# A change to a kernel

A Trainium2 kernel in raw Bass. Each change is traced through the code before it is run; then its result is given, and at the end why.

## The inputs

From the reference program:

~~~python
kernel_name = 'mk_seq_preln_d2_jaxref_r8_7f65f9'
~~~

The reference program's inputs, by name, type and shape:

~~~text
L0_attn_x: float32 [4, 512, 128]
L0_attn_time_decay: float32 [128]
L0_attn_time_first: float32 [128]
L0_attn_time_shift: float32 [1, 1, 128]
L0_attn_Wk: float32 [128, 128]
L0_attn_Wv: float32 [128, 128]
L0_attn_Wr: float32 [128, 128]
L0_attn_Wck: float32 [512, 128]
L0_attn_Wcv: float32 [128, 512]
L0_attn_Wcr: float32 [128, 128]
L0_attn_ln1_w: float32 [128]
L0_attn_ln1_b: float32 [128]
L0_attn_ln2_w: float32 [128]
L0_attn_ln2_b: float32 [128]
L0_ffn_gate_w: float32 [8, 128]
L0_ffn_gate_b: float32 [8]
L0_ffn_w1: float32 [8, 256, 128]
L0_ffn_b1: float32 [8, 256]
L0_ffn_w3: float32 [8, 256, 128]
L0_ffn_b3: float32 [8, 256]
L0_ffn_w2: float32 [8, 128, 128]
L0_ffn_b2: float32 [8, 128]
L0_ffn_sw1: float32 [256, 128]
L0_ffn_sb1: float32 [256]
L0_ffn_sw3: float32 [256, 128]
L0_ffn_sb3: float32 [256]
L0_ffn_sw2: float32 [128, 128]
L0_ffn_sb2: float32 [128]
L1_attn_ln1_g: float32 [128]
L1_attn_ln1_b: float32 [128]
L1_attn_w_qkv: float32 [128, 384]
L1_attn_alpha_head: float32 [16]
L1_attn_w_out: float32 [128, 128]
L1_attn_ln2_g: float32 [128]
L1_attn_ln2_b: float32 [128]
L1_attn_w1: float32 [128, 1024]
L1_attn_b1: float32 [1024]
L1_attn_w2: float32 [1024, 128]
L1_attn_b2: float32 [128]
L1_attn_alpha: float32 []
L1_ffn_router_w: float32 [16, 128]
L1_ffn_router_bias: float32 [16]
L1_ffn_up_proj: float32 [16, 128, 64]
L1_ffn_gate_proj: float32 [16, 128, 64]
L1_ffn_down_proj: float32 [16, 64, 128]
L1_ffn_sh_gate: float32 [128, 128]
L1_ffn_sh_up: float32 [128, 128]
L1_ffn_sh_down: float32 [128, 128]
~~~

## The kernel

This version passes the check below. Parts that the changes do not touch are left out, as marked.

~~~python
from contextlib import ExitStack
import concourse.bass as bass
from concourse import mybir
F32 = mybir.dt.float32
ACT = mybir.ActivationFunctionType
ALU = mybir.AluOpType
AX = mybir.AxisListType.X
P = 128
B, T = 4, 512
N = B * T
NT = N // P
QT = T // P
EPS = 1e-5
EB, ED = 8, 16
UNITS = 9
RING = 3
HEADS, DK, TOPK = 16, 8, 64
HG = 4
NI = HEADS // HG * B
SCALE = DK ** -0.5
# ... lines 21 to 30 stand in the diff
NCOLS = C_MB1 + HID // P
class Marks:
    def __init__(self, engine, sem):
        self.engine, self.sem, self.k = engine, sem, 0
    def clear(self):
        self.engine.sem_clear(self.sem)
        self.k = 0
    def mark(self, ins):
        ins.then_inc(self.sem, 1)
        self.k += 1
        return self.k
    def need(self, k):
        self.engine.wait_ge(self.sem, k)
    def link(self, ins):
        self.need(self.mark(ins))
class Chain:
    def __init__(self, engine, sem):
        self.engine, self.sem, self.base, self.k = engine, sem, 0, 0
# ... lines 49 to 54 left out
    def leave(self, per, total):
        assert self.k == per, self.k
        self.base, self.k = total, 0
    @property
    def total(self):
# ... lines 60 to 66 stand in the diff
            return ctx.enter_context(nc.sbuf_tensor(name, shape, F32))
        sems = {}
        def S(name):
            if name not in sems:
                sems[name] = ctx.enter_context(nc.semaphore(name))
            return sems[name]
        bank = [ctx.enter_context(nc.psum_tensor(f"bank{i}", [P, 512], F32)) for i in range(8)]
        SLOT = B * (T + 1)
        NSLOT = 17
        arena = sb("arena", [P, NSLOT * SLOT])
        def flat(n, w=N):
            return arena[:, n * SLOT:n * SLOT + w]
# ... lines 79 to 82 left out
        cols = sb("cols", [P, NCOLS])
        rows = sb("rows", [P, EB + ED + NG * 2 * G])
        cst = sb("cst", [P, cst_d.shape[1]])
        ident = cst[:, 0:P]
# ... lines 87 to 90 left out
        ytok = sb("ytok", [P, NT, P])
        feat = sb("feat", [P, N])
        stats = sb("stats", [P, NT, 6])
        mv = sb("mv", [P, NT, 2])
        rstd = sb("rstd", [P, 2, NT])
        shiftc = sb("shiftc", [P, 4])
        small = sb("small", [P, 8, NT])
        rt = sb("rt", [P, EB + ED])
        b2 = sb("b2", [EB + 1, P])
# ... lines 100 to 104 left out
        wck = flat(WA)[:, 4 * P:8 * P]
        wcv = flat(WA)[:, 8 * P:12 * P]
        htok = flat(0).rearrange("p (t c) -> p t c", t=NT)
        htok_b = htok_c = flat(12).rearrange("p (t c) -> p t c", t=NT)
        htok_d = flat(3).rearrange("p (t c) -> p t c", t=NT)
# ... lines 110 to 119 stand in the diff
        assert 5 * G * T <= 11 * SLOT
        work = [temp(13, n) for n in range(4)]
        slow = temp(16, 3)
        junk = [temp(14, n) for n in range(4)]
        cstc = sb("cstc", [P, P + HEADS + WIN + 1])
# ... lines 125 to 131 stand in the diff
        ksum = sb("ksum", [P, B])
        rmax = sb("rmax", [P, 2, G])
        nmax = sb("nmax", [P, 2, G])
        nthr = sb("nthr", [P, 2, G])
# ... lines 136 to 143 stand in the diff
        flags = sb("flags", [1, G + 1])
        block = ctx.enter_context(nc.Block())
        WU = {"B": (wb_d, 5 * P + 5), "D": (wd_d, 3 * P + 1)}
        @block.sync
        def _(sp):
            sp.dma_start(cst[:, :], cst_d).then_inc(S("ld_const"), 16)
            sp.dma_start(cols[:, :], cols_d).then_inc(S("ld_const"), 16)
            sp.dma_start(rows[:, :], rows_d).then_inc(S("ld_const"), 16)
            for b in range(B):
                sp.dma_start(xres[:, QT * b:QT * (b + 1), :], x_d[b]).then_inc(S(f"ld_x{b}"), 16)
            sp.dma_start(flat(WA)[:, 0:12 * P], wa_d).then_inc(S("ld_wa"), 16)
            sp.dma_start(rt[:, :], rt_d).then_inc(S("ld_b"), 16)
            sp.dma_start(b2[:, :], b2_d).then_inc(S("ld_b"), 16)
            def moe_weights(tag, free):
                src, w = WU[tag]
                for u in range(RING):
                    sp.dma_start(flat(u)[:, 0:w], src[u]).then_inc(S(f"{tag}_w{u}"), 16)
                with sp.Fori(1, UNITS // RING) as i:
                    for u in range(RING):
                        sp.wait_ge(S(f"{tag}_down"), i * (RING * B) - (RING * B) + B * (u + 1))
                        sp.dma_start(flat(u)[:, 0:w],
                                     src[bass.ds(i * RING + u, 1), :, :].rearrange("a p n -> p (a n)")
                                     ).then_inc(S(f"{tag}_w{u}"), 16)
            sp.wait_ge(S("A_out"), B)
            moe_weights("B", None)
            sp.wait_ge(S("B_out"), B)
            sp.dma_start(wqkv, wqkv_d).then_inc(S("ld_qkv"), 16)
            sp.dma_start(cstc[:, :], cstc_d).then_inc(S("ld_qkv"), 16)
            for n, (src, ready) in enumerate(((qc, "C_q"), (kc_, "C_kc"))):
                sp.wait_ge(S(ready), B)
                for g in range(HG):
                    sp.dma_start(qk_scr[n, B * g:B * (g + 1)].rearrange("b r t -> r b t"),
                                 src[32 * g:32 * g + 32, :].rearrange("p (b t) -> p b t", b=B)
                                 ).then_inc(S("C_qkout"), 16)
            sp.wait_ge(S("C_qkout"), 16 * 2 * HG)
            def load_qk(i, dyn):
                for n, dst in enumerate((q_cur, k_cur)):
                    for h in range(HG):
                        if dyn:
                            src = qk_scr[n][bass.ds(i, 1), DK * h:DK * (h + 1), :].rearrange("a r t -> (a r) t")
# ... lines 184 to 212 stand in the diff
            sp.wait_ge(S("C_out"), B)
            moe_weights("D", None)
            for b in range(B):
                sp.wait_ge(S("D_out"), b + 1)
                sp.dma_start(out_d[b], xres[:, QT * b:QT * (b + 1), :]).then_inc(S("stored"), 16)
            sp.wait_ge(S("stored"), 16 * B)
        @block.gpsimd
        def _(gp):
            def masks(tag, rows_n, at, cwT):
                gp.wait_ge(S(f"{tag}_cwT"), B)
                def unit(i, u, first):
                    gp.wait_ge(S(f"{tag}_w{u}"), i * 16 + 16)
                    gp.sem_inc(S("gp_passed"), 1)
                    for c in range(B):
                        if not (first and u == 0 and c < 2):
                            k = i * (RING * B) + (B * u + c)
                            gp.wait_ge(S(f"{tag}_bc"), k - 1)
                            gp.sem_inc(S("gp_passed"), 1)
                        gp.tensor_scalar(temp(4, c % 2)[0:rows_n, :], cwT[0:rows_n, c * T:(c + 1) * T],
                                         flat(u)[0:rows_n, at:at + 1], None, ALU.mult).then_inc(S(f"{tag}_msk"), 1)
                for u in range(RING):
                    unit(0, u, True)
                with gp.Fori(1, UNITS // RING) as i:
                    for u in range(RING):
# ... lines 237 to 252 stand in the diff
                last = None
                for j in range(G + 1):
                    if j < G:
                        gp.tensor_scalar(prob[s][:, j, :], prob[s][:, j, :], cc[:, s, j:j + 1], 1.0, ALU.mult, ALU.mult)
                        new = me.mark(gp.tensor_scalar(sparse[:, j, :], sparse[:, j, :], cc[:, s, G + j:G + j + 1],
                                                       1.0, ALU.mult, ALU.mult))
                    if j:
                        me.need(last)
                        gp.tensor_tensor(sparse[:, j - 1, :], sparse[:, j - 1, :], prob[s][:, j - 1, :],
                                         ALU.add).then_inc(S("C_mix"), 1)
                    last = new
# ... lines 264 to 270 stand in the diff
            body(NI)
            masks("D", ED + 1, 3 * P, flat(3))
        @block.scalar
        def _(act):
            def ln(tag, dst, w=None, b=None):
                act.wait_ge(S("ln_var"), int(tag[2]))
                act.activation(rstd[:, :, :], rstd[:, :, :], ACT.Sqrt).then_inc(S("ln_std"), 1)
                for c in range(B):
                    act.wait_ge(S("ln_T"), ln_count(tag, c))
                    if w is None:
                        act.activation(dst[:, c * T:(c + 1) * T], bank[c][:, :], ACT.Copy).then_inc(S("ln_F"), 1)
                    else:
                        act.activation(dst[:, c * T:(c + 1) * T], bank[c][:, :], ACT.Identity,
                                       bias=b, scale=w).then_inc(S("ln_F"), 1)
            def chunk(n, c):
                return flat(n)[:, c * T:(c + 1) * T]
            act.wait_ge(S("ld_const"), 48)
            ln("ln1", feat, col("ln1w"), col("ln1b"))
            for c in range(B):
                act.wait_ge(S("A_kv"), c + 1)
                act.activation(chunk(1, c), bank[c][:, :], ACT.Copy).then_inc(S("A_kvs"), 1)
                act.activation(chunk(2, c), bank[4 + c][:, :], ACT.Copy).then_inc(S("A_kvs"), 1)
# ... lines 293 to 302 left out
            for s in range(B * 4):
# ... lines 304 to 306 left out
                act.activation(temp(4, s % 4), bank[4 + s % 2][:, :], ACT.Relu).then_inc(S("A_rl"), 1)
            def route(tag, ln_tag, ne):
                act.wait_ge(S(f"{tag}_ex"), 1)
                act.activation(flat(5)[:, 0:NT * ne], flat(5)[:, 0:NT * ne], ACT.Exp).then_inc(S(f"{tag}_exp"), 1)
                for c in range(B):
                    act.wait_ge(S(f"{tag}_cwTp"), c + 1)
                    act.activation(flat(3)[0:ne + 1, c * T:(c + 1) * T], bank[4 + c][0:ne + 1, :],
                                   ACT.Copy).then_inc(S(f"{tag}_cwT"), 1)
            def acc_out(tag):
                for c in range(B):
                    act.wait_ge(S(f"{tag}_acc"), 1)
                    act.activation(chunk(8, c), bank[c][:, :], ACT.Copy).then_inc(S(f"{tag}_accs"), 1)
            ln("ln3", feat)
            route("B", "ln3", EB)
            def unit_b(i, u, first):
                for c in range(B):
                    k = i * (RING * B) + (B * u + c)
                    def bias(n):
                        return flat(u)[:, 5 * P + n:5 * P + n + 1]
                    act.wait_ge(S("B_h1e"), k + 1)
                    act.activation(temp(5, c % 2), bank[4 + (5 * c) % 4][:, :], ACT.Identity,
                                   bias=bias(0)).then_inc(S("B_t1"), 1)
                    act.wait_ge(S("B_h1o"), k + 1)
                    act.activation(temp(5, 2 + c % 2), bank[4 + (5 * c + 2) % 4][:, :], ACT.Identity,
                                   bias=bias(1)).then_inc(S("B_t2"), 1)
# ... lines 332 to 342 left out
            for c in range(B):
                act.wait_ge(S("C_pq"), c + 1)
                act.activation(chunk(13, c), bank[4 + c][:, :], ACT.Copy).then_inc(S("C_q"), 1)
            for c in range(B):
                act.wait_ge(S("C_pk"), c + 1)
                act.activation(chunk(14, c), bank[c][:, :], ACT.Identity,
                               accum_out=ksum[:, c:c + 1]).then_inc(S("C_k"), 1)
            va = v_all.rearrange("p (g t c) -> p g t c", g=HG, t=NT)
            for t in range(NT):
                act.wait_ge(S("C_v"), t + 1)
                act.activation(va[:, :, t, :], bank[4 + t % 4][:, 0:P].rearrange("p (g c) -> p g c", g=HG),
                               ACT.Copy).then_inc(S("C_vs"), 1)
            for c in range(B):
                act.wait_ge(S("C_kT"), c + 1)
                act.activation(chunk(0, c), bank[c][:, :], ACT.Copy).then_inc(S("C_ktok"), 1)
            act.wait_ge(S("C_var"), 1)
            sv = sig_all[:, :].rearrange("p (g b h q) -> p g b h q", g=HG, b=B, h=HG)
            for c in range(B):
                for q in range(QT):
                    src = bank[6][:, (c * QT + q) * HEADS:(c * QT + q + 1) * HEADS]
                    ins = act.activation(sv[:, :, c, :, q], src.rearrange("p (g h) -> p g h", g=HG), ACT.Sqrt)
# ... lines 364 to 379 stand in the diff
                act.activation(prob[s][:, j, :], score[s][:, j, :], ACT.Exp, bias=nmax[:, s, j:j + 1],
# ... lines 381 to 430 stand in the diff
            ln("ln5", feat, col("aln2g"), col("aln2b"))
            for c in range(B):
                for j in range(HID // P):
                    s = c * (HID // P) + j
                    act.wait_ge(S("C_h"), s + 1)
                    if s >= 4:
                        act.wait_ge(S("C_dn"), s - 3)
                    act.activation(temp(2, s % 4), bank[4 + s % 2][:, :], ACT.Gelu,
                                   bias=cols[:, C_MB1 + j:C_MB1 + j + 1]).then_inc(S("C_gl"), 1)
                act.wait_ge(S("C_dn"), (c + 1) * (HID // P))
                act.activation(chunk(12, c), bank[c][:, :], ACT.Identity, bias=col("mb2")).then_inc(S("C_mo"), 1)
            ln("ln6", feat)
            route("D", "ln6", ED)
            def unit_d(i, u, first):
                for c in range(B):
                    k = i * (RING * B) + (B * u + c)
                    act.wait_ge(S("D_g"), k + 1)
                    act.activation(temp(5, c % 2), bank[4 + (3 * c) % 4][:, :], ACT.Silu).then_inc(S("D_sil"), 1)
# ... lines 449 to 455 left out
        def _(dve):
            link = Chain(dve, S("dve_self"))
            v = nc.vector
            def ln(tag, src, dst, double, dst_y=None):
                for t in range(NT):
                    if tag == "ln1" and t % QT == 0:
                        dve.wait_ge(S(f"ld_x{t // QT}"), 16)
# ... lines 463 to 468 left out
                v.tensor_scalar(rstd[:, 1, :], mv[:, :, 1], 1.0 + EPS, EPS * EPS, ALU.mult,
                                ALU.add).then_inc(S("ln_var"), 1)
# ... lines 471 to 483 left out
            def chunk(n, c):
                return flat(n)[:, c * T:(c + 1) * T]
# ... lines 486 to 497 left out
            for c in range(B):
# ... lines 499 to 502 left out
                v.scalar_tensor_tensor(chunk(X_, c)[:, 1:T], h[:, 0:T - 1], shiftc[:, 1:2],
                                       chunk(TMP, c)[:, 1:T], ALU.mult, ALU.add).then_inc(S("A_xxx"), 1)
# ... lines 505 to 513 left out
            v.scalar_tensor_tensor(bt(E2), bt(K_), col("u"), bt(MX), ALU.add, ALU.subtract).then_inc(S("A_e2x"), 1)
# ... lines 515 to 539 left out
            for c in range(B):
                dve.wait_ge(S("A_zT"), c + 1)
                ins = v.tensor_tensor(tok(ytok, c), tok(ytok, c), bank[c][:, :], ALU.add)
# ... lines 543 to 545 left out
            for c in range(B):
# ... lines 547 to 551 left out
                v.scalar_tensor_tensor(chunk(X_, c)[:, 1:T], h[:, 0:T - 1], ts,
                                       chunk(TMP, c)[:, 1:T], ALU.mult, ALU.add).then_inc(S("A_xx2"), 1)
            dve.wait_ge(S("A_rcs"), B)
            for c in range(B):
                for j in range(4):
# ... lines 557 to 560 left out
                    v.tensor_tensor(temp(5, s % 4), temp(4, s % 4), temp(4, s % 4), ALU.mult).then_inc(S("A_sq"), 1)
                dve.wait_ge(S("A_vv"), 4 * (c + 1))
                v.tensor_tensor(chunk(7, c), chunk(3, c), bank[6 + c % 2][:, :], ALU.mult).then_inc(S("A_vz"), 1)
            for c in range(B):
                dve.wait_ge(S("A_vT"), c + 1)
                ins = v.tensor_tensor(tok(xres, c), tok(xres, c), bank[c][:, :], ALU.add)
                ins.then_inc(S("A_out"), 1)
            dve.wait_ge(S("A_out"), B)
            def route(tag, ne, soft):
# ... lines 570 to 577 left out
                logits, bias = bank[4][:, 0:NT * ne].rearrange("p (t e) -> p t e", e=ne), \
# ... lines 579 to 607 left out
                else:
                    v.tensor_tensor(flat(EX)[:, 0:NT], small[:, 3, :], small[:, 2, :],
                                    ALU.subtract)
                    v.memset(flat(EX)[:, NT:NT * ne], 0.0).then_inc(S(f"{tag}_ex"), 1)
# ... lines 612 to 618 left out
                    v.tensor_tensor(cw[:, :, 0:ne], e3(OH), e3(OH + 2), ALU.add).then_inc(S(f"{tag}_cw"), 1)
            def add_back(tag):
                for c in range(B):
                    dve.wait_ge(S(f"{tag}_oT"), c + 1)
                    v.tensor_tensor(tok(xres, c), tok(xres, c), bank[4 + c][:, :], ALU.add).then_inc(S(f"{tag}_out"), 1)
# ... lines 624 to 626 left out
            def unit_b(i, u, first):
                for c in range(B):
                    k = i * (RING * B) + (B * u + c)
                    def bias(n):
# ... lines 631 to 635 left out
                    v.tensor_scalar(temp(6, 2 + c % 2), temp(7, c % 2), 7.0, None, ALU.min).then_inc(S("B_g"), 1)
                    dve.wait_ge(S("B_h3o"), k + 1)
                    dve.wait_ge(S("B_t2"), k + 1)
                    v.scalar_tensor_tensor(temp(7, 2 + c % 2), bank[4 + (5 * c + 3) % 4][:, :], bias(3),
                                           temp(5, 2 + c % 2), ALU.add, ALU.mult).then_inc(S("B_po"), 1)
# ... lines 641 to 664 left out
            v.tensor_scalar(gv, gv, -1.0, 1.0, ALU.mult, ALU.add)
# ... lines 666 to 671 left out
            for c in range(B):
                dve.wait_ge(S("C_gram"), c + 1)
                v.tensor_tensor(temp(1, c)[:, 0:P], bank[4 + c][:, 0:P], blockmask, ALU.mult).then_inc(S("C_gm"), 1)
            for c in range(B):
                dve.wait_ge(S("C_gq"), c + 1)
                v.tensor_tensor(chunk(2, c), chunk(13, c), bank[c][:, :], ALU.mult).then_inc(S("C_qgq"), 1)
            dve.wait_ge(S("C_sig"), 1)
# ... lines 679 to 719 stand in the diff
                def fix():
                    dve.reg_load(any_bad, flags[0:1, G:G + 1].bitcast(mybir.dt.uint32))
                    with dve.If_ne(any_bad, 0):
                        with dve.Fori(0, G) as t:
                            dve.reg_load(bad, flags[0:1, bass.ds(t, 1)].bitcast(mybir.dt.uint32))
                            with dve.If_ne(bad, 0):
                                here = Marks(dve, S("dve_slow"))
                                here.clear()
                                here.link(v.tensor_copy(slow, score[o].rearrange("p j t -> p (j t)")[:, bass.ds(t * T, T)]))
                                for _ in range(TOPK // 8):
                                    here.link(v.max(hi[:, :], slow))
                                    here.link(v.match_replace(slow, hi[:, :], slow, FILL))
                                here.link(v.scalar_tensor_tensor(
                                    sparse.rearrange("p j t -> p (j t)")[:, bass.ds(t * T, T)], slow, FILL,
                                    prob[o].rearrange("p j t -> p (j t)")[:, bass.ds(t * T, T)],
# ... lines 735 to 753 stand in the diff
                    me.link(v.tensor_tensor(h3[0], places.unsqueeze(1).broadcast_to([P, G, WIN]), wide(r),
                                            ALU.is_equal))
                    v.tensor_tensor(h3[1], h3[0], cand[:, :, 0:WIN], ALU.mult)
                    me.link(v.tensor_tensor(h3[2], h3[0], cand[:, :, 1:], ALU.mult))
                    me.link(v.tensor_reduce(thr[:, 1:3, :].rearrange("p k j -> p (k j)"),
# ... lines 759 to 766 stand in the diff
                            dve.wait_ge(S("C_pT"), (n - 2) * G + j + 1)
                        me.mark(v.scalar_tensor_tensor(sparse[:, j, :], score[o][:, j, :], thr[:, 1, j:j + 1],
# ... lines 769 to 774 stand in the diff
                    fix()
                    me.link(v.reciprocal(zz[:, o, :], zz[:, o, :]))
                    at = (n - 1) * 2 * G
# ... lines 778 to 796 stand in the diff
                    ins = v.scalar_tensor_tensor(tok(ytok, c), bank[4 + c][:, :], col("alpha"), tok(ytok, c),
                                                 ALU.mult, ALU.add)
                link(ins)
            token_add("C_aT", None)
            ln("ln5", ytok, htok_d, False)
            token_add("C_mT", None)
            for c in range(B):
                v.tensor_tensor(tok(xres, c), tok(xres, c), tok(ytok, c), ALU.add).then_inc(S("C_out"), 1)
# ... lines 805 to 807 left out
            def unit_d(i, u, first):
                for c in range(B):
# ... lines 810 to 812 left out
                    v.tensor_tensor(temp(9, c % 2), temp(5, c % 2), bank[4 + (3 * c + 1) % 4][:, :],
# ... lines 814 to 827 left out
        def _(pe):
            mm = nc.tensor.matmul
            def chunk(n, c):
                return flat(n)[:, c * T:(c + 1) * T]
# ... lines 832 to 844 left out
            for c in range(B):
                pe.wait_ge(S("A_xxx"), c + 1)
                mm(bank[c][:, :], wk, chunk(13, c), start=True, stop=True)
                mm(bank[4 + c][:, :], wv, chunk(13, c), start=True, stop=True).then_inc(S("A_kv"), 1)
            for c in range(B):
                pe.wait_ge(S("A_kvs"), 2 * (c + 1))
                mm(bank[c][:, :], wr, chunk(13, c), start=True, stop=True).then_inc(S("A_r"), 1)
# ... lines 852 to 855 left out
            for c in range(B):
                pe.wait_ge(S("A_xx2"), c + 1)
                mm(bank[c][:, :], wcr, chunk(13, c), start=True, stop=True).then_inc(S("A_rc"), 1)
# ... lines 859 to 888 left out
            def moe(tag, ne, products, sel, tail):
                npr = len(products) + 1
                def step(i, u, c, first):
                    k = i * (RING * B) + (B * u + c)
                    if c == 0:
                        pe.wait_ge(S(f"{tag}_w{u}"), i * 16 + 16)
                    for n, (done, w, reader, lag) in enumerate(products):
                        if not (first and u == 0 and c < lag):
                            pe.wait_ge(S(reader), k - lag + 1)
                        mm(bank[4 + (npr * c + n) % 4][:, :], flat(u)[:, w * P:(w + 1) * P],
                           feat[:, c * T:(c + 1) * T], start=True, stop=True).then_inc(S(done), 1)
                    reader, lag = sel[1], sel[2]
                    if not (first and u == 0 and c < lag):
                        pe.wait_ge(S(reader), k - lag + 1)
                    pe.wait_ge(S(f"{tag}_msk"), k + 1)
                    mm(bank[4 + (npr * c + npr - 1) % 4][:, :], sel[0], temp(4, c % 2)[0:ne + 1, :],
                       start=True, stop=True).then_inc(S(f"{tag}_bc"), 1)
                def down(i, u, c, first):
                    k = i * (RING * B) + (B * u + c)
                    pe.wait_ge(S(f"{tag}_a"), k + 1)
                    mm(bank[c][:, :], flat(u)[:, len(products) * P:(len(products) + 1) * P], temp(9, 2 + c % 2),
                       start=(first and u == 0), stop=False, skip_group_check=True).then_inc(S(f"{tag}_down"), 1)
# ... lines 911 to 947 left out
            for t in range(NT):
# ... lines 949 to 952 left out
                mm(bank[4 + t % 4][:, 0:P], feat[:, t * P:(t + 1) * P], wqkv[:, 2 * P:],
                   start=True, stop=True).then_inc(S("C_v"), 1)
# ... lines 955 to 958 left out
            pe.wait_ge(S("C_vs"), NT)
            for c in range(B):
                pe.wait_ge(S("C_ktok"), c + 1)
                for t in range(QT):
                    kt = chunk(0, c)[:, t * P:(t + 1) * P]
                    ins = mm(bank[4 + c][:, 0:P], kt, kt, start=(t == 0), stop=(t == QT - 1))
                ins.then_inc(S("C_gram"), 1)
            for c in range(B):
                pe.wait_ge(S("C_gm"), c + 1)
                mm(bank[c][:, :], temp(1, c)[:, 0:P], chunk(13, c), start=True, stop=True).then_inc(S("C_gq"), 1)
            for c in range(B):
                pe.wait_ge(S("C_qgq"), c + 1)
                for q in range(QT):
                    ins = mm(bank[6][:, (c * QT + q) * HEADS:(c * QT + q + 1) * HEADS],
# ... lines 973 to 979 stand in the diff
                if wait_free:
# ... lines 981 to 994 stand in the diff
                n = 2 * i + s if isinstance(i, int) else i * 2 + s
# ... lines 996 to 1020 stand in the diff
            step(0, 0, True, True, False, False)
            step(0, 1, True, True, True, False)
            with pe.Fori(1, NI - 1) as i:
                step(i, 0, True, True, True, True)
                step(i, 1, True, True, True, True)
            step(NI - 1, 0, True, True, True, True)
            step(NI - 1, 1, True, False, True, True)
# ... lines 1028 to 1035 stand in the diff
                to_tokens(chunk(12, c), c, bank[4 + c]).then_inc(S("C_aT"), 1)
            ln("ln5", htok_d)
            pe.wait_ge(S("ld_mlp"), 32)
            pe.wait_ge(S("ln_F"), ln_count("ln5", B - 1))
            NH = HID // P
            def hidden(s):
# ... lines 1042 to 1044 left out
                mm(bank[4 + s % 2][:, :], flat(1)[:, j * P:(j + 1) * P], feat[:, c * T:(c + 1) * T],
# ... lines 1046 to 1048 left out
            for s in range(NH * B):
# ... lines 1050 to 1053 left out
                mm(bank[c][:, :], flat(1)[:, HID + j * P:HID + (j + 1) * P], temp(2, s % 4),
# ... lines 1055 to 1061 left out
            def tail_d():
                pe.wait_ge(S("D_down"), UNITS * B)
                pe.sem_inc(S("D_acc"), 1)
# ... lines 1065 to 1068 left out
def kernel(**inputs):
# ... lines 1070 to 1106 left out
    for h in range(HEADS):
        cstc[DK * h:DK * h + DK, DK * h:DK * h + DK] = 1 / T
        cstc[DK * h:DK * h + DK, P + h] = 1
    cstc[:, P + HEADS:P + HEADS + WIN] = np.arange(WIN, dtype=f)
    cstc[:, P + HEADS + WIN] = 1
# ... lines 1112 to 1119 left out
    xt = x["L0_attn_x"].reshape(B, QT, P, P).transpose(0, 2, 1, 3)
    nc = bacc.Bacc("TRN2", target_bir_lowering=False, num_devices=1)
    arrays, args = {}, []
    for name, a in (("x", xt), ("cols", cols), ("rows", rows), ("cst", cst), ("cstc", cstc),
                    ("wa", wa), ("wb", wb), ("b2", b2),
                    ("rt", rt), ("wqkv", wqkv), ("wo", wo), ("wm1", wm1), ("wm2", wm2), ("wd", wd)):
        a = np.ascontiguousarray(a)
# ... lines 1127 to 1133 stand in the diff
    got = r.results[0]["out_dram"]
    return np.ascontiguousarray(got.transpose(0, 2, 1, 3).reshape(B, T, P))
~~~

## The check

Each version is built for the chip and then run in the instruction-level simulator with its race detector on. The run must end, and the outputs must be finite and agree with the reference within bounds. A version can fail by a data race, a semaphore race, a deadlock, NaN or inf, wrong values, a read of memory that it has not written, or a refusal by the build. The simulator fills memory that was never written with NaN and refuses most reads of bytes that still belong to an earlier tile.

## Change 1, to the kernel above

~~~diff
--- before.py
+++ after.py
@@ -21,10 +21,10 @@
 FILL = -3.0e38
 G = 8
 NG = HEADS * B * QT // G
-WIN = 16
+WIN = 8
 AIM = TOPK - WIN / 2 + 0.5
-Z0 = 1.225
-GAIN = (1 / 115.0, 1 / 140.0)
+Z0 = 1.185
+GAIN = 1 / 115.0
 HID = 8 * P
 COLS = ["ln1w", "ln1b", "ln2w", "ln2b", "ts", "u", "aln1g", "aln1b", "aln2g", "aln2b", "mb2", "alpha"]
 C_MB1 = len(COLS)
@@ -60,7 +60,7 @@
         return self.base + self.k
 def ln_count(tag, c):
     return B * (int(tag[2]) - 1) + c + 1
-def build(nc, x_d, cols_d, rows_d, cst_d, cstc_d, wa_d, wb_d, b2_d, rt_d, wqkv_d, wo_d, wm1_d, wm2_d, wd_d, qk_scr, o_scr, out_d):
+def build(nc, x_d, cols_d, rows_d, cst_d, cstc_d, wa_d, wb_d, b2_d, rt_d, wqkv_d, wo_d, wm1_d, wm2_d, wd_d, qk_scr, out_d):
     ctx = ExitStack()
     with ctx:
         def sb(name, shape):
@@ -110,10 +110,10 @@
         def temp(slot, n):
             return flat(slot)[:, n * T:(n + 1) * T]
         V_ALL = 12
-        qc, kc_, oc = flat(13), flat(14), flat(2)
+        qc, kc_ = flat(13), flat(14)
         v_all = flat(V_ALL)
-        q_cur, k_cur, v_cur, o_cur = (temp(15, n) for n in range(4))
-        v_curv = v_cur.rearrange("p (k h c) -> p k h c", k=QT, h=HG)
+        q_cur, k_cur = (temp(15, n) for n in range(2))
+        o_tok = flat(3).rearrange("p (t c) -> p t c", t=NT)
         score = [arena[:, n * G * T:(n + 1) * G * T].rearrange("p (j t) -> p j t", j=G) for n in range(2)]
         prob = [arena[:, n * G * T:(n + 1) * G * T].rearrange("p (j t) -> p j t", j=G) for n in range(2, 4)]
         sparse = arena[:, 4 * G * T:5 * G * T].rearrange("p (j t) -> p j t", j=G)
@@ -125,7 +125,8 @@
         blockmask, headsel = cstc[:, 0:P], cstc[:, P:P + HEADS]
         places, onescol = cstc[:, P + HEADS:P + HEADS + WIN], cstc[:, P + HEADS + WIN:]
         wqkv = flat(16)[:, 0:3 * P]
-        pT = [sb(f"pT{n}", [P, QT, T]) for n in range(2)]
+        pT = [sb(f"pT{n}", [P, QT, P]) for n in range(4)]
+        o_all = sb("o_all", [P, NG * G * DK])
         hi = sb("hi", [P, 8])
         sig_all = sb("sig_all", [P, NG * G])
         gates = sb("gates", [P, NG * 2 * G])
@@ -136,8 +137,9 @@
         cnt = sb("cnt", [P, 2, G])
         zz = sb("zz", [P, 2, 2 * G])
         cc = sb("cc", [P, 2, 2 * G])
-        sg = sb("sg", [P, 2, G])
-        step_ = sb("step_", [P, G])
+        gain = sb("gain", [P, 2, G])
+        exc = sb("exc", [P, 2, G])
+        move = sb("move", [P, 3, G])
         cand = sb("cand", [P, G, WIN + 1])
         hit = sb("hit", [P, 3, G * WIN])
         thr = sb("thr", [P, 4, G])
@@ -184,29 +186,13 @@
                         else:
                             src = qk_scr[n, i, DK * h:DK * (h + 1), :]
                         sp.dma_start(dst[32 * h:32 * h + DK, :], src).then_inc(S("C_qk"), 16)
-            def store_o(i, dyn):
-                sp.wait_ge(S("C_o"), i + 2)
-                for h in range(HG):
-                    if dyn:
-                        dst = o_scr[bass.ds(i, 1), DK * h:DK * (h + 1), :].rearrange("a r t -> (a r) t")
-                    else:
-                        dst = o_scr[i, DK * h:DK * (h + 1), :]
-                    sp.dma_start(dst, o_cur[32 * h:32 * h + DK, :]).then_inc(S("C_od"), 16)
-                sp.wait_ge(S("C_od"), i * 64 + 64)
-                sp.sem_inc(S("C_osent"), 1)
-            sp.sem_inc(S("C_osent"), 1)
             load_qk(0, False)
             sp.wait_ge(S("C_s"), 2 * G)
             load_qk(1, False)
             with sp.Fori(1, NI - 1) as i:
                 sp.wait_ge(S("C_s"), i * (2 * G) + 2 * G)
                 load_qk(i + 1, True)
-                store_o(i - 1, True)
-            store_o(NI - 2, False)
-            store_o(NI - 1, False)
-            for g in range(HG):
-                sp.dma_start(oc[32 * g:32 * g + 32, :].rearrange("p (b t) -> p b t", b=B),
-                             o_scr[B * g:B * (g + 1)].rearrange("b r t -> r b t")).then_inc(S("ld_o"), 16)
+            sp.wait_ge(S("C_pv"), NG * G + 2 * G)
             sp.dma_start(flat(0)[:, 0:P], wo_d).then_inc(S("ld_wo"), 16)
             sp.dma_start(flat(1)[:, 0:HID], wm1_d).then_inc(S("ld_mlp"), 16)
             sp.dma_start(flat(1)[:, HID:2 * HID], wm2_d).then_inc(S("ld_mlp"), 16)
@@ -237,16 +223,7 @@
                         unit(i, u, False)
             gp.wait_ge(S("ld_const"), 48)
             masks("B", EB + 1, 5 * P + 4, flat(3))
-            gp.wait_ge(S("C_qkv"), 1)
-            gp.memset(v_cur, 0.0).then_inc(S("gp_self"), 1)
-            gp.wait_ge(S("gp_self"), 1)
             me = Marks(gp, S("gp_loop"))
-            def value(i):
-                gp.wait_ge(S("C_pv"), i * HG + 2)
-                gp.sem_inc(S("gp_passed"), 1)
-                src = v_all[:, i * P:(i + 1) * P] if isinstance(i, int) else v_all[:, bass.ds(i * P, P)]
-                gp.tensor_copy(v_cur.rearrange("p (a c) -> p a c", c=32)[:, :, 0:DK],
-                               src.rearrange("p (a c) -> p a c", c=DK)).then_inc(S("C_v"), 1)
             def mix(n, s):
                 gp.wait_ge(S("C_cc"), n + 1)
                 gp.sem_inc(S("gp_passed"), 1)
@@ -264,7 +241,6 @@
             def body(i):
                 me.clear()
                 mix(2 * (i - 1) + 0 if isinstance(i, int) else (i - 1) * 2, 0)
-                value(i - 1)
                 mix(2 * (i - 1) + 1 if isinstance(i, int) else (i - 1) * 2 + 1, 1)
             with gp.Fori(1, NI) as i:
                 body(i)
@@ -364,16 +340,20 @@
             ins.then_inc(S("C_sig"), 1)
             act.wait_ge(S("C_vs"), NT)
             act.wait_ge(S("C_q"), B)
-            act.sem_inc(S("C_qkv"), 1)
             act.sem_inc(S("C_o"), 1)
             act.sem_inc(S("C_pTs"), 2)
-            def count(n, s, j, done, first=False):
-                if j >= 4:
-                    act.wait_ge(S(done), n * G + j - 3)
-                elif done == "C_c1" and not first:
-                    act.wait_ge(S("C_c3"), n * G + j - 3)
-                act.activation(junk[j % 4], score[s][:, j, :], ACT.Sign, bias=nthr[:, s, j:j + 1],
-                               accum_out=cnt[:, s, j:j + 1]).then_inc(S(done), 1)
+            def count(n, s, k, first=False):
+                for j in range(G):
+                    if k == 0:
+                        act.wait_ge(S("C_take"), n * G + j + 1)
+                    elif j == 0:
+                        act.wait_ge(S(f"C_n{k}"), n + 1)
+                    if j >= 4:
+                        act.wait_ge(S(f"C_c{k + 1}"), n * G + j - 3)
+                    elif k == 0 and not first:
+                        act.wait_ge(S("C_c4"), n * G + j - 3)
+                    act.activation(junk[j % 4], score[s][:, j, :], ACT.Sign, bias=nthr[:, s, j:j + 1],
+                                   accum_out=cnt[:, s, j:j + 1]).then_inc(S(f"C_c{k + 1}"), 1)
             def exp(n, s, j):
                 if j == 0:
                     act.wait_ge(S("C_nm"), n + 1)
@@ -381,50 +361,42 @@
                                scale=SCALE, accum_out=zz[:, s, j:j + 1]).then_inc(S("C_exp"), 1)
             def pt_out(n, j):
                 act.wait_ge(S("C_pT"), n * G + j + 1)
-                if j % QT == 0:
-                    act.wait_ge(S("C_pv"), n * 2 + j // QT + 1)
-                q = j % QT
-                act.activation(pT[j // QT][:, :, q * P:(q + 1) * P],
+                act.wait_ge(S("C_pv"), n * G + j + 1 + (2 * G - 4))
+                act.activation(pT[j % 4][:, :, :],
                                bank[5 + j % 2][:, :].rearrange("p (k q) -> p k q", k=QT),
                                ACT.Copy).then_inc(S("C_pTs"), 1)
             def step(i, s, cur, prev, old):
                 n = 2 * i + s if isinstance(i, int) else i * 2 + s
-                for j in range(G):
-                    if cur:
-                        act.wait_ge(S("C_take"), n * G + j + 1)
-                        count(n, s, j, "C_c1", first=isinstance(n, int) and n == 0)
-                for j in range(G):
+                if cur:
+                    count(n, s, 0, first=isinstance(n, int) and n == 0)
+                for j in range(5):
                     if prev:
                         exp(n - 1, 1 - s, j)
-                    if old and j in (2, 4, 6):
-                        pt_out(n - 2, j // 2 - 1)
                 if cur:
-                    act.wait_ge(S("C_n1"), n + 1)
-                for j in range(G):
-                    if cur:
-                        count(n, s, j, "C_c2")
-                    if old and j in (1, 4, 7):
-                        pt_out(n - 2, 3 + j // 3)
+                    count(n, s, 1)
+                for j in range(5, G):
+                    if prev:
+                        exp(n - 1, 1 - s, j)
+                for j in range(4):
+                    if old:
+                        pt_out(n - 2, j)
                 if cur:
-                    act.wait_ge(S("C_n2"), n + 1)
-                for j in range(G):
-                    if old and j in (0, 3):
-                        pt_out(n - 2, 6 + j // 3)
-                    if cur:
-                        count(n, s, j, "C_c3")
-            def out_done(i):
-                act.wait_ge(S("C_pv"), i * HG + HG + 2)
-                act.wait_ge(S("C_osent"), i + 1)
-                act.activation(o_cur, bank[4][:, :], ACT.Copy).then_inc(S("C_o"), 1)
+                    count(n, s, 2)
+                for j in range(4, G):
+                    if old:
+                        pt_out(n - 2, j)
+                if cur:
+                    count(n, s, 3)
             step(0, 0, True, False, False)
             step(0, 1, True, True, False)
             with act.Fori(1, NI) as i:
                 step(i, 0, True, True, True)
                 step(i, 1, True, True, True)
-                out_done(i - 1)
             step(NI, 0, False, True, True)
             step(NI, 1, False, False, True)
-            out_done(NI - 1)
+            for c in range(B):
+                act.wait_ge(S("C_oT"), c + 1)
+                act.activation(chunk(2, c), bank[4 + c][:, :], ACT.Copy).then_inc(S("C_oTs"), 1)
             for c in range(B):
                 act.wait_ge(S("C_ao"), c + 1)
                 act.activation(chunk(12, c), bank[c][:, :], ACT.Copy).then_inc(S("C_aos"), 1)
@@ -679,41 +651,45 @@
             dve.wait_ge(S("C_qkout"), 16 * 2 * HG)
             me = Marks(dve, S("dve_loop"))
             any_bad, bad = dve.alloc_register("any_bad"), dve.alloc_register("bad")
-            def step(i, s, cur, prev):
+            def step(i, s, cur, prev, old):
                 static = isinstance(i, int)
                 n = 2 * i + s if static else i * 2 + s
                 o = 1 - s
                 def take():
                     at = n * G
                     sig = sig_all[:, at:at + G] if static else sig_all[:, bass.ds(at, G)]
-                    v.tensor_copy(sg[:, s, :], sig)
+                    v.tensor_scalar(gain[:, s, :], sig, -GAIN / 2, None, ALU.mult)
                     v.tensor_scalar(nthr[:, s, :], sig, -Z0, None, ALU.mult)
                     for j in range(G):
                         dve.wait_ge(S("C_s"), n * G + j + 1)
                         ins = v.tensor_scalar(score[s][:, j, :], bank[j % 4][:, :], 1.0, None, ALU.mult, ALU.max,
                                               accum_out=rmax[:, s, j:j + 1])
                         ins.then_inc(S("C_take"), 1)
-                def newton(k, counted, done):
-                    dve.wait_ge(S(counted), n * G + G)
-                    me.link(v.scalar_tensor_tensor(step_[:, :], cnt[:, s, :], T - 2 * AIM, sg[:, s, :],
-                                                   ALU.add, ALU.mult))
-                    v.scalar_tensor_tensor(nthr[:, s, :], step_[:, :], -GAIN[k] / 2, nthr[:, s, :],
-                                           ALU.mult, ALU.add).then_inc(S(done), 1)
+                def update(k):
+                    dve.wait_ge(S(f"C_c{k}"), n * G + G)
+                    new, old = exc[:, k % 2, :], exc[:, 1 - k % 2, :]
+                    me.link(v.tensor_scalar(new, cnt[:, s, :], T - 2 * AIM, None, ALU.add))
+                    squared = me.mark(v.tensor_tensor(move[:, 0, :], new, new, ALU.mult))
+                    if k > 1:
+                        me.link(v.tensor_tensor(move[:, 1, :], new, old, ALU.mult))
+                        v.scalar_tensor_tensor(move[:, 2, :], move[:, 0, :], (WIN - 0.5) ** 2, new, ALU.is_gt, ALU.mult)
+                        me.link(v.tensor_scalar(move[:, 1, :], move[:, 1, :], 0.0, -0.5, ALU.is_lt, ALU.mult))
+                        me.link(v.scalar_tensor_tensor(gain[:, s, :], move[:, 1, :], 1.0, gain[:, s, :],
+                                                       ALU.add, ALU.mult))
+                    else:
+                        me.need(squared)
+                        me.link(v.scalar_tensor_tensor(move[:, 2, :], move[:, 0, :], (WIN - 0.5) ** 2, new,
+                                                       ALU.is_gt, ALU.mult))
+                    me.link(v.tensor_tensor(move[:, 2, :], move[:, 2, :], gain[:, s, :], ALU.mult))
+                    v.tensor_tensor(nthr[:, s, :], nthr[:, s, :], move[:, 2, :], ALU.add).then_inc(S(f"C_n{k}"), 1)
                 def window(j):
                     buf = work[j % 4:j % 4 + 2]
-                    a = [me.mark(v.scalar_tensor_tensor(buf[k], score[o][:, j + k, :], cand[:, j + k, 0:1],
-                                                        score[o][:, j + k, :], ALU.is_lt, ALU.mult)) for k in (0, 1)]
-                    b = []
+                    below = [me.mark(v.scalar_tensor_tensor(buf[k], score[o][:, j + k, :], cand[:, j + k, 0:1],
+                                                            score[o][:, j + k, :], ALU.is_lt, ALU.mult))
+                             for k in (0, 1)]
                     for k in (0, 1):
-                        me.need(a[k])
-                        b.append(me.mark(v.max(cand[:, j + k, 1:9], buf[k])))
-                    c = []
-                    for k in (0, 1):
-                        me.need(b[k])
-                        c.append(me.mark(v.match_replace(buf[k], cand[:, j + k, 1:9], buf[k], FILL)))
-                    for k in (0, 1):
-                        me.need(c[k])
-                        last = me.mark(v.max(cand[:, j + k, 9:17], buf[k]))
+                        me.need(below[k])
+                        last = me.mark(v.max(cand[:, j + k, 1:], buf[k]))
                     return last
                 def wide(x):
                     return x.unsqueeze(2).broadcast_to([P, G, WIN])
@@ -735,19 +711,24 @@
                                     ALU.is_equal, ALU.mult, accum_out=zz[:, o, bass.ds(t + G, 1)]))
                             dve.nop()
                         dve.nop()
+                def maxima():
+                    dve.wait_ge(S("C_take"), n * G + G)
+                    v.tensor_scalar(nmax[:, s, :], rmax[:, s, :], -SCALE, None, ALU.mult).then_inc(S("C_nm"), 1)
                 if cur:
                     take()
+                    maxima()
+                if old:
+                    keep_out(n - 3)
                 if prev:
-                    dve.wait_ge(S("C_c3"), n * G)
-                    first = me.mark(v.tensor_scalar(cand[:, :, 0], nthr[:, o, :], -1.0, None, ALU.mult))
-                    if cur:
-                        dve.wait_ge(S("C_take"), n * G + G)
-                        v.tensor_scalar(nmax[:, s, :], rmax[:, s, :], -SCALE, None, ALU.mult).then_inc(S("C_nm"), 1)
-                    me.need(first)
+                    dve.wait_ge(S("C_c4"), n * G)
+                    me.link(v.tensor_scalar(cand[:, :, 0], nthr[:, o, :], -1.0, None, ALU.mult))
                     for j in range(0, G, 2):
                         last = window(j)
-                        if cur and j == 2:
-                            newton(0, "C_c1", "C_n1")
+                        if cur and j == 0:
+                            update(1)
+                    me.need(last)
+                    if cur:
+                        update(2)
                     r, good = thr[:, 0, :], thr[:, 3, :]
                     me.link(v.tensor_scalar(r, cnt[:, o, :], -0.5, TOPK - T / 2, ALU.mult, ALU.add))
                     h3 = [hit[:, k, :].rearrange("p (j w) -> p j w", j=G) for k in range(3)]
@@ -759,8 +740,6 @@
                                             hit[:, 1:3, :].rearrange("p k (j w) -> p (k j) w", j=G), AX, ALU.add))
                     me.link(v.scalar_tensor_tensor(good, thr[:, 2, :], 0.0, thr[:, 1, :], ALU.max, ALU.is_lt))
                     dve.sem_inc(S("C_good"), 1)
-                    if cur:
-                        newton(1, "C_c2", "C_n2")
                     for j in range(G):
                         dve.wait_ge(S("C_exp"), (n - 1) * G + j + 1)
                         if not (static and n < 2):
@@ -769,6 +748,8 @@
                                                        prob[o][:, j, :], ALU.is_ge, ALU.mult,
                                                        accum_out=zz[:, o, G + j:G + j + 1]))
                     me.need(me.k)
+                    if cur:
+                        update(3)
                     dve.wait_ge(S("C_flag"), n)
                     me.link(v.tensor_scalar(flags[:, 0:G], bank[7][0:1, 0:G], P - 0.5, None, ALU.is_lt))
                     me.link(v.tensor_reduce(flags[:, G:G + 1], flags[:, 0:G], AX, ALU.max))
@@ -778,19 +759,33 @@
                     gt = gates[:, at:at + 2 * G] if static else gates[:, bass.ds(at, 2 * G)]
                     v.tensor_tensor(cc[:, o, :], zz[:, o, :], gt, ALU.mult).then_inc(S("C_cc"), 1)
                 else:
-                    dve.wait_ge(S("C_take"), G)
-                    v.tensor_scalar(nmax[:, s, :], rmax[:, s, :], -SCALE, None, ALU.mult).then_inc(S("C_nm"), 1)
-                    newton(0, "C_c1", "C_n1")
-                    newton(1, "C_c2", "C_n2")
+                    for k in (1, 2, 3):
+                        update(k)
+            def keep_out(m):
+                dve.wait_ge(S("C_pv"), m * G + G + 2 * G)
+                w = G * DK
+                dst = o_all[:, m * w:m * w + w] if isinstance(m, int) else o_all[:, bass.ds(m * w, w)]
+                v.tensor_copy(dst, bank[4][:, 0:w]).then_inc(S("C_o"), 1)
             me.clear()
-            step(0, 0, True, False)
-            step(0, 1, True, True)
-            with dve.Fori(1, NI) as i:
+            step(0, 0, True, False, False)
+            step(0, 1, True, True, False)
+            me.clear()
+            step(1, 0, True, True, False)
+            step(1, 1, True, True, True)
+            with dve.Fori(2, NI) as i:
                 me.clear()
-                step(i, 0, True, True)
-                step(i, 1, True, True)
+                step(i, 0, True, True, True)
+                step(i, 1, True, True, True)
             me.clear()
-            step(NI, 0, False, True)
+            step(NI, 0, False, True, True)
+            keep_out(NG - 2)
+            keep_out(NG - 1)
+            dve.wait_ge(S("C_o"), NG + 1)
+            for b in range(B):
+                for q in range(QT):
+                    src = o_all[:, :].rearrange("p (g b s q d) -> p g b s q d", g=HG, b=B, s=HG, q=QT)
+                    v.tensor_copy(o_tok[:, b * QT + q, :].rearrange("p (g s d) -> p g s d", g=HG, s=HG),
+                                  src[:, :, b, :, q, :]).then_inc(S("C_otok"), 1)
             def token_add(tag, out_sem):
                 for c in range(B):
                     dve.wait_ge(S(tag), c + 1)
@@ -973,7 +968,7 @@
                              chunk(2, c)[:, q * P:(q + 1) * P], headsel, start=True, stop=True)
             ins.then_inc(S("C_var"), 1)
             pe.wait_ge(S("C_sig"), 1)
-            pe.sem_inc(S("C_pv"), 2)
+            pe.sem_inc(S("C_pv"), 2 * G)
             def scores(i, s, j, wait_free):
                 n = 2 * i + s if isinstance(i, int) else i * 2 + s
                 h, q = 2 * s + j // QT, j % QT
@@ -981,14 +976,15 @@
                     pe.wait_ge(S("C_take"), n * G + j - 3)
                 mm(bank[j % 4][:, :], q_cur[32 * h:32 * h + DK, q * P:(q + 1) * P],
                    k_cur[32 * h:32 * h + DK, :], start=True, stop=True).then_inc(S("C_s"), 1)
-            def pv(n, i, s, h):
-                pe.wait_ge(S("C_pTs"), n * G + QT * (h + 1) + 2)
-                if s == 0 and h == 0:
-                    pe.wait_ge(S("C_o"), i + 1)
-                    pe.wait_ge(S("C_v"), NT + 1 + i)
-                at = 32 * (2 * s + h)
+            def pv(n, i, s, j):
+                pe.wait_ge(S("C_pTs"), n * G + j + 1 + 2)
+                if j == 0:
+                    pe.wait_ge(S("C_o"), n + 1)
+                w = HG * DK
                 for kc in range(QT):
-                    ins = mm(bank[4][at:at + 32, :], v_curv[:, kc, 2 * s + h, :], pT[h][:, kc, :],
+                    at = i * P + kc * w + (2 * s + j // QT) * DK
+                    vals = v_all[:, at:at + DK] if isinstance(i, int) else v_all[:, bass.ds(at, DK)]
+                    ins = mm(bank[4][:, j * DK:(j + 1) * DK], pT[j % 4][:, kc, :], vals,
                              start=(kc == 0), stop=(kc == QT - 1))
                 ins.then_inc(S("C_pv"), 1)
             def step(i, s, cur, ahead, prev, old):
@@ -996,25 +992,26 @@
                 if cur:
                     for j in range(4, G):
                         scores(i, s, j, True)
-                for half in range(2):
+                for j in range(G):
                     if old:
-                        for j in range(QT * half, QT * half + QT):
-                            pe.wait_ge(S("C_mix"), (n - 2) * G + j + 1)
-                            pe.wait_ge(S("C_pTs"), (n - 2) * G + j + 1)
-                            for kc in range(QT):
-                                ins = nc.tensor.transpose(bank[5 + j % 2][:, kc * P:(kc + 1) * P],
-                                                          sparse[:, j, kc * P:(kc + 1) * P], ident)
-                            ins.then_inc(S("C_pT"), 1)
-                    if half == 0 and ahead:
+                        pe.wait_ge(S("C_mix"), (n - 2) * G + j + 1)
+                        pe.wait_ge(S("C_pTs"), (n - 2) * G + j + 1)
+                        for kc in range(QT):
+                            ins = nc.tensor.transpose(bank[5 + j % 2][:, kc * P:(kc + 1) * P],
+                                                      sparse[:, j, kc * P:(kc + 1) * P], ident)
+                        ins.then_inc(S("C_pT"), 1)
+                    if j == QT and ahead:
                         if s == 1:
                             pe.wait_ge(S("C_qk"), (i + 2) * (16 * 2 * HG))
-                        for j in range(4):
-                            scores(i + s, 1 - s, j, True)
-                    if half == 1 and prev:
+                        for a in range(4):
+                            scores(i + s, 1 - s, a, True)
+                    if j == G - 2 and prev:
                         pe.wait_ge(S("C_good"), n)
                         mm(bank[7][0:1, 0:G], onescol, thr[:, 3, :], start=True, stop=True).then_inc(S("C_flag"), 1)
-                    if old:
-                        pv(n - 2, i - 1, s, half)
+                    if old and j:
+                        pv(n - 2, i - 1, s, j - 1)
+                if old:
+                    pv(n - 2, i - 1, s, G - 1)
             pe.wait_ge(S("C_qk"), 16 * 2 * HG)
             for j in range(4):
                 scores(0, 0, j, False)
@@ -1028,8 +1025,13 @@
             step(NI, 0, False, False, True, True)
             step(NI, 1, False, False, False, True)
             pe.wait_ge(S("ld_wo"), 16)
-            pe.wait_ge(S("ld_o"), 16 * HG)
-            for c in range(B):
+            for c in range(B):
+                for t in range(QT):
+                    pe.wait_ge(S("C_otok"), QT * c + t + 1)
+                    ins = nc.tensor.transpose(bank[4 + c][:, t * P:(t + 1) * P], o_tok[:, QT * c + t, :], ident)
+                ins.then_inc(S("C_oT"), 1)
+            for c in range(B):
+                pe.wait_ge(S("C_oTs"), c + 1)
                 mm(bank[c][:, :], flat(0)[:, 0:P], chunk(2, c), start=True, stop=True).then_inc(S("C_ao"), 1)
             for c in range(B):
                 pe.wait_ge(S("C_aos"), c + 1)
@@ -1127,7 +1129,6 @@
         arrays[f"{name}_dram"] = a
         args.append(nc.dram_tensor(f"{name}_dram", a.shape, _mybir.dt.from_np(a.dtype), kind="ExternalInput").ap())
     args.append(nc.dram_tensor("qk_scratch", (2, NI, HG * DK, T), F32, kind="Internal").ap())
-    args.append(nc.dram_tensor("o_scratch", (NI, HG * DK, T), F32, kind="Internal").ap())
     args.append(nc.dram_tensor("out_dram", (B, P, QT, P), F32, kind="ExternalOutput").ap())
     build(nc, *args)
     r = run(nc, [arrays], core_ids=[0])
~~~

### Trace

1. The hunks, in order.
- Constants: `WIN` 16→8, `Z0` 1.185, `GAIN` scalar.
- `build` loses `o_scr`.
- Views: `oc`, `v_cur`, `o_cur` go; `o_tok = flat(3)` comes.
- `pT` becomes four [P,4,128] buffers; `o_all` [P,2048] is new.
- `gain`, `exc`, `move` replace `sg`, `step_`.
- sync: `store_o` and the `oc` load go; a `C_pv` wait comes before `wo`.
- gpsimd: memset and `value` go.
- scalar: four counts per tile, `pt_out` per j, `out_done` gone, `C_oT` copies added.
- vector: `update`, `window`, `maxima`, `keep_out`, `o_tok` copies.
- tensor: `pv` is transposed into bank 4 columns; output transposes into banks 4..7.
- Host: `o_scratch` goes.

2. Sizes. NI = 16, NG = 32, G = 8. The old `pT` took 2·2048·4 = 16384 bytes; the new one takes 4·512·4 = 8192 and `o_all` 8192. `hit`, `cand` and `cstc` shrink, and the small tensors add under 200 bytes. Space is not in question.

3. Does `pv` pick the right values? `v_all` is written as `(g t c)` with t = 16, c = 32, so group g, batch b, key block kc sit at g·512 + b·128 + kc·32. With i = 4g+b the read is `i * P + kc * w + (2*s + j//QT)*DK`, w = 32: the same address plus head·8. The stationary operand `pT[j % 4][:, kc, :]` is [keys, queries], so the output is [queries, 8] at columns 8j..8j+7 of bank 4. Layout agrees.

4. Bank 4 holds eight groups, each with `start=(kc == 0)`. The Trainium skill's PSUM page says the first matmul clears the written-bits of the whole bank in its quadrants but not the data. Groups run one after another, so group j has finished before j+1 clears bits; nothing adds onto group j later. Data of all eight remain for `keep_out`.

5. `C_o` counts. Scalar adds 1; `keep_out(m)` adds 1. `pv(n)` waits n+1, thus keep_out(0..n-1). n=0: 1, from scalar. n=31: 32. `keep_out(0)` needs pv(0), which needed scalar's increment, so the two engines' increments are ordered. Final wait NG+1 = 33 = 1+32. `keep_out` calls: n=3 gives m=0; the loop i=2..15 gives 1..28; n=32 gives 29; then 30 and 31. None is missing.

6. `C_pv` starts at 16. `keep_out(m)` waits 8m+24: all eight of tile m. `pt_out(n,j)` waits 8n+j+13, that is j-3 groups of this tile, so group j-4, which read the same `pT[j%4]`, is done. For j=0 it is group 4 of the previous tile. sync waits 272 = 256+16, all groups. `C_pTs` starts at 2: `pv` waits 8n+j+3, its own copy; the transpose waits 8n+j+1, the copy of j-2 from the same bank 5/6.

7. Does a cycle form in a middle step n? Vector: take (scores 4..7 are at the head of PE's step n), maxima, keep_out(n-3) (PE finished it in step n-1), `C_c4` ≥ 8n (scalar's end of step n-1), window, update(1), the rest of the windows, update(2), `C_good`, sparse, update(3). Scalar: count 0, exp 0..4, count 1, exp 5..7, pt_out 0..3, count 2, pt_out 4..7, count 3. PE's pv(n-2,0) needs keep_out(n-3), early in step n. PE's pv 4 needs pt_out 4, after count 2, which needs update(2), before any sparse wait. PE's `C_good` at j=6 is given before the sparse loop; sparse j=7 needs transpose 7, needing pt_out 5. No edge returns. At s=1, `C_qk` ≥ (i+2)·128 needs load i+1, issued after all scores of i. No hang.

8. Does vector's step n-1 keep_out block scalar's count 3? Keep_out(n-3) needs pt_out(n-3,7), which precedes count 3 of n-1 and follows count 2, given by update(2). Closed.

9. `update` hazards. `gain` is written in `take` without a link, but later `C_take` increments on the same engine precede scalar's counts, and update(1) waits `C_c1`. `exc`: k=1 writes row 1, k=2 row 0 with old row 1, k=3 row 1 with old row 0; each write is linked. In k>1 `move[0]` is marked, then the link on `move[1]` waits for both. The unmarked `move[2]` precedes two links before its read. `nthr` is rewritten only after all eight counts, and scalar resumes on `C_n{k}`.

10. Does unlinked `nthr` reach `cand`? Update(3)'s write is seen by scalar through `C_n3`, and vector then waits `C_c4` ≥ 8n. `cnt[o]` is read after that wait and is next overwritten only after the next `C_take`. Junk ring: for j<4 of count 0 the `C_c4` wait is 8n+j-3, which is entry j+4 of the previous tile, the same buffer. Other counts follow `C_n{k}`, whose sender waited for all eight.

11. `window`: `buf` at j=4 reuses work[0:2]; the needs at j=2 exceed j=0's last mark, so its max has completed. `cand[:, j, 1:]` is eight wide, as `v.max` gives.

12. Numerics. cnt = 2c-512, so new = 2(c-60.5). |new| > 7.5 moves only when c is outside 57..64; inside, r = 64-c is 0..7, covered by eight places. c too high gives new > 0, gain < 0, nthr falls, the threshold rises: right sign. An opposite sign pair halves gain. A row still outside gives `thr[1]` = 0, is not good, and goes to `fix`, which finds the exact 64. Poor convergence costs time, not values.

13. Is prob overwritten early? exp(n-1) writes the buffer of tile n-3. Scalar's pt_out(n-3,7), earlier in its order, waited `C_pT`, which waited `C_mix`. Sparse writes still wait for `C_pT` of n-2.

14. `o_all` index: ((g·4+b)·2+s)·64 + (hh·4+q)·8 + d, equal to `(g b s q d)` with s the four heads. `o_tok` columns are g·32+head·8+d, the channel order of the old `oc`. The copy has three free dims.

15. Tail. `o_tok` lies over score[1]/prob[0]; their last other readers precede pv(31). Transposes into banks 4..7: bank 4 follows keep_out(31); banks 5/6 were copied before pv(31,7); bank 7's flags were read earlier by vector. Scalar writes `chunk(2,c)` after `C_oT`; PE waits `C_oTs`. `ln5` rewrites flat(3) only after `C_aT`, behind every `C_oT` transpose. `wo` and `wm` loads wait for 272, which follows all reads of slots 0 and 1.

16. Gpsimd's removed waits guarded only `v_cur`; `mix` still waits `C_cc`. The vector `me.clear()` calls follow a linked last mark. PE's dynamic moving slice uses the register-offset form used elsewhere on vector; register capacity is not shown.

17. Weighing: the riskiest new access is vector's read of bank 4 against PE's next `pv`, closed by `pe.wait_ge(S("C_o"), n + 1)` and the `C_pv` wait in `keep_out`. No fault was found in the printed lines; the forecast is a pass, with the dynamic slices on PE as the residue.

Verdict before the run: it passes the check (chance of passing: 83 in 100).

### Result

The version passed the check.

## Why change 1 passed

A near version failed with a data race:

~~~text
PsumBankConflict: PSUM bank conflict (core 0): DVE READ(bank4) and the earlier PE WRITE(bank4) both use PSUM bank 4, partitions 0-31, and nothing orders them: the earlier instruction is PE instruction #655 and engine DVE is only synchronized with PE instructions through #647.
Prior Instruction I-5895 :  PE Matmult out=[dt.float32@bank4_set+120:[[512, 128], [1, 8]]] in=[dt.float32@arena_set:R[PE_tmp_5858][[34884, 128], [1, 8]], dt.float32@pT3_set+384:[[512, 128], [1, 128]]] start_tensor_calc=False stop_tensor_calc=True tile_size=(128, 128) tile_position=(0, 0)  update:S[C_pv]++1
[cut]
~~~

From that version to this one:

~~~diff
--- before.py
+++ after.py
@@ -341,5 +341,5 @@
             act.wait_ge(S("C_vs"), NT)
             act.wait_ge(S("C_q"), B)
-            act.sem_inc(S("C_o"), 2)
+            act.sem_inc(S("C_o"), 1)
             act.sem_inc(S("C_pTs"), 2)
             def count(n, s, k, first=False):
@@ -718,4 +718,6 @@
                     take()
                     maxima()
+                if old:
+                    keep_out(n - 3)
                 if prev:
                     dve.wait_ge(S("C_c4"), n * G)
@@ -760,11 +762,9 @@
                     for k in (1, 2, 3):
                         update(k)
-                if old:
-                    keep_out(n - 3, o)
-            def keep_out(m, half):
+            def keep_out(m):
                 dve.wait_ge(S("C_pv"), m * G + G + 2 * G)
                 w = G * DK
                 dst = o_all[:, m * w:m * w + w] if isinstance(m, int) else o_all[:, bass.ds(m * w, w)]
-                v.tensor_copy(dst, bank[4][:, half * w:half * w + w]).then_inc(S("C_o"), 1)
+                v.tensor_copy(dst, bank[4][:, 0:w]).then_inc(S("C_o"), 1)
             me.clear()
             step(0, 0, True, False, False)
@@ -779,7 +779,7 @@
             me.clear()
             step(NI, 0, False, True, True)
-            keep_out(NG - 2, 0)
-            keep_out(NG - 1, 1)
-            dve.wait_ge(S("C_o"), NG + 2)
+            keep_out(NG - 2)
+            keep_out(NG - 1)
+            dve.wait_ge(S("C_o"), NG + 1)
             for b in range(B):
                 for q in range(QT):
@@ -985,5 +985,5 @@
                     at = i * P + kc * w + (2 * s + j // QT) * DK
                     vals = v_all[:, at:at + DK] if isinstance(i, int) else v_all[:, bass.ds(at, DK)]
-                    ins = mm(bank[4][:, (s * G + j) * DK:(s * G + j + 1) * DK], pT[j % 4][:, kc, :], vals,
+                    ins = mm(bank[4][:, j * DK:(j + 1) * DK], pT[j % 4][:, kc, :], vals,
                              start=(kc == 0), stop=(kc == QT - 1))
                 ins.then_inc(S("C_pv"), 1)
~~~

The easiest place to break is bank 4: PE writes each tile's eight groups there and DVE copies them out with `keep_out`. `C_o` starts at 1 and each `keep_out` adds 1, so `pe.wait_ge(S("C_o"), n + 1)` holds pv(n) until `keep_out(n-1)` has finished. In the other direction, `keep_out(m)` waits for `C_pv` ≥ 8m+24, the end of tile m. Only one engine has the bank at a time.

The near version started `C_o` at 2 and alternated column halves. The same wait then asked only for `keep_out(n-2)`, so PE could write tile n-2 while DVE read tile n-3 in the other half. The message names the PE write at +120, which is (1·8+7)·8, so s=1, j=7, with `pT3_set+384`, kc=3. The DVE read is likely `keep_out(n-3)`, half 0. DVE being synchronized through #647 also fits. #655 is the last of the four matmuls of group 7, and four of group 6 come before those, so #647 is likely the last transpose of j=7, which the sparse loop's `C_pT` wait covers.

The deciding rule is stated by the message and by the Trainium skill's PSUM page: disjoint columns of one bank and quadrant still collide. The page says that a chip raises an error there and that readers mostly get wrong data (not run here). Calling `keep_out` early in the step is needed too: with a start of 1, pv(n-2) waits for `keep_out(n-3)`, and at its old place that call would follow the sparse loop, whose `C_pT` waits need PE to get past pv(n-2,0).

The trace in hindsight. Step 5 decided it, with steps 6 and 17: n+1 against a start of 1, and 8m+24 for the read. Step 4 covers the written-bits but not the bank conflict.

Step 8 is false in its pairing: "vector's step n-1 keep_out" is `keep_out(n-4)`, while `keep_out(n-3)`, which it then discusses, is called in step n. Its conclusion stands, because `keep_out(n-4)` needs `pt_out(n-4,7)`, which scalar issues in step n-2, before count 3 of that step.

The other counts hold when redone: 272 = 256+16, 33 = 1+32, and c outside 57..64 for |new| > 7.5.

The pass settles step 16's doubt about PE's dynamic slices and registers for this build and this simulator. It settles nothing about a chip.

To carry over. When one engine fills a PSUM bank tile by tile and another drains it, check that the writer's wait, less the semaphore's starting value, covers the drain of the tile just before. Splitting the bank by columns does not permit overlap.
